# A change to a kernel

A Trainium2 kernel in raw Bass. Each change is traced through the code before it is run; then its result is given, and at the end why.

## The inputs

From the reference program:

~~~python
kernel_name = 'mk_adj_preln_d4_adj_r2_82f669'
~~~

The reference program's inputs, by name, type and shape:

~~~text
x: float32 [8, 1024, 128]
adj: int32 [8, 1024, 1024]
L0_gnn_W: float32 [256, 128]
L0_gnn_b: float32 [128]
L1_gnn_W: float32 [128, 128]
L1_gnn_a: float32 [256, 1]
L2_gnn_W: float32 [128, 128]
L2_gnn_b: float32 [128]
L2_gnn_a: float32 [4, 64]
L3_gnn_W: float32 [128, 128]
L3_gnn_a: float32 [256, 1]
~~~

## The kernel

This version passes the check below. Parts that the changes do not touch are left out, as marked.

~~~python
from contextlib import ExitStack
import concourse.bass as bass
from concourse import mybir
P = 128
F32 = mybir.dt.float32
BF16 = mybir.dt.bfloat16
I32 = mybir.dt.int32
U32 = mybir.dt.uint32
ALU = mybir.AluOpType
ACT = mybir.ActivationFunctionType
AX = mybir.AxisListType
S = 25
EPS = 1e-5
SLOPE = 0.2
RSQRT_SEED = 0x5F3759DF
STEEP = 2.0 ** 100
class Chain:
    def __init__(self, eng, sem):
        self.eng, self.sem, self.n = eng, sem, 0
    def __call__(self, ins):
        self.n += 1
        return ins.then_inc(self.sem, 1)
    def settle(self, n=None):
        self.eng.wait_ge(self.sem, self.n if n is None else n)
    def restart(self):
        self.settle()
        self.eng.sem_clear(self.sem)
        self.n = 0
def graph_layers(nc, x, adj, w0, b0, w1, a1, w2, b2, a2, w3, a3, out):
    B, N, C = x.shape
    T = N // P
    HEADS = [0, 1, a2.shape[0], 1]
    HM = max(HEADS)
    G0 = [0, 0, 1, 1 + HM]
    NG = sum(HEADS)
    GROUPS = [0, 1, 2, 1]
    A0 = [0, 0, T, 3 * T]
    NA = 4 * T
    QUAD = 4
    Q = N // QUAD
    KV = 8 * ((S + 7) // 8)
    SLOTS = 3
    ROWS = N + 1
    CH = 2
    TC = T // CH
    assert C == P and N % P == 0 and T == 8 and HM == 4 and B % 2 == 0
    H0_TURNS = (3, 5)
    def width(layer):
        return C // HEADS[layer] + 1
    def second_group(layer, i):
        if layer != 2 or not -1 <= i < T - 1:
            return []
        return [(HM // 2 + q // T, q % T) for q in range(2 * i + 3 if i >= 0 else 0, min(2 * i + 5, 2 * T))]
    ALONE = T // 2
    def shared(k, t):
        return k != G0[2] or t < ALONE
    def rough_count(k, t):
        return k * T - (k > G0[2]) * (T - ALONE) + t + 1
    NR = rough_count(NG - 1, T - 1)
    LISTS = {
        (1, -1): (3, 2), (1, 0): (4, 3), (1, 3): (5, 4), (2, -1): (6, 5), (2, 8): (7, 6), (3, -1): (None, 7),
        (3, 2): (8, None), (3, 4): (9, 8), (3, 6): (10, 9),
    }
    MAXIMA = {(1, -1): 0, (1, 5): 1, (2, 0): 2, (2, 12): 3, (3, -1): 4, (3, 0): 5, (3, 3): 6, (3, 7): 7}
    TURNS = {(1, -1): 4, (1, 1): 5, (1, 5): 6, (1, 7): 7, (3, 1): 8, (3, 3): 9, (3, 5): 10, (3, 7): 11}
    CODES = {(1, -1): 3, (1, 0): 4, (1, 3): 5, (2, -1): 6, (2, 8): 7, (3, 2): 8, (3, 4): 9, (3, 6): 10}
    HALF_NORMS = ((1, 6), (2, 12))
    EARLY = 3
    def ahead(b, t, more2):
        return [(b + 1 + t // T, t % T)] if t < T or more2 else []
    table = nc.dram_tensor("h0_table", (B * ROWS, C), F32).ap()
    table_v = table.rearrange("(b r) c -> b r c", r=ROWS)
    x_v = x.rearrange("b (t p) c -> b p t c", p=P)
    out_v = out.rearrange("b (t p) c -> b p t c", p=P)
    adj_v = adj.rearrange("b (t p) n -> b t p n", p=P)
    with ExitStack() as ctx:
        def sb(name, shape, dt=F32):
            return ctx.enter_context(nc.sbuf_tensor(name, shape, dt))
        def ps(name, shape, dt=F32):
            return ctx.enter_context(nc.psum_tensor(name, shape, dt))
        def sem(name):
            return ctx.enter_context(nc.semaphore(name))
        ident = sb("ident", [P, P])
        ident_bf = sb("ident_bf", [P, P], BF16)
        ones = sb("ones", [P, P])
# ... lines 86 to 91 left out
        b0_row = sb("b0_row", [1, C])
        wr = [None] + [sb(f"wr{l}", [P, C + 3 * HEADS[l]]) for l in (1, 2, 3)]
        wa1 = [None] + [sb(f"wa1_{l}", [P, HEADS[l], P]) for l in (1, 2, 3)]
        b2_all = sb("b2_all", [P, C + 3 * HM])
        b2_col = sb("b2_col", [P, 1])
# ... lines 97 to 107 left out
        near = sb("near", [P, KV * QUAD])
        index = sb("index", [P, T, KV], U32)
        idle = sb("idle", [1, 2])
        gathered = sb("gathered", [P, SLOTS, S * C])
        agg = sb("agg", [P, T, C])
        x_next = sb("x_next", [P, T, C])
        xc = sb("xc", [P, T, C])
        h = sb("h", [P, T, C])
        hT = sb("hT", [P, N])
        stats = sb("stats", [P, T, 6])
        meanvar_one = sb("meanvar_one", [P, T, 2])
        meanvar = sb("meanvar", [P, B, T, 2])
        var = sb("var", [P, B, T])
        root = sb("root", [P, B, T])
# ... lines 122 to 147 left out
        room = edges[:, :, :, :].bitcast(F32).rearrange("p h t n -> p (h t n)")
        x_all = room[:, 0:B * T * C].rearrange("p (b t c) -> p b t c", b=B, t=T)
        h_all = room[:, B * T * C:2 * B * T * C].rearrange("p (b t c) -> p b t c", b=B, t=T)
        b2_row = aggT[0:1, 2 * P:2 * P + C + 3 * HM]
        w_turned = (hT[:, C:2 * C], hT[:, 2 * C:3 * C])
        ps_mask = ps("ps_mask", [P, T, P], BF16)
        ps_x = ps("ps_x", [P, 2, 512])
        ps_s = ps("ps_s", [P, 2, 512])
        ps_acc = ps("ps_acc", [P, 2, 512])
        ps_small = ps("ps_small", [P, 512])
        ps_code = ps_small[:, 512 - Q:512]
        ps_w = [ps_acc[:, 0, :], ps_acc[:, 1, :]]
        ps_wa = [ps_s[:, 0, :], ps_acc[:, 0, :], ps_acc[:, 1, :]]
        def s1_row(g):
            return (ps_s, ps_x)[g % 2][:, :, :]
        weights_in = sem("weights_in")
        consts_ready = sem("consts_ready")
        diag_ready = sem("diag_ready")
        wprep_ps = sem("wprep_ps")
        wprep_sb = sem("wprep_sb")
        weights_ready = sem("weights_ready")
        all_loaded = [sem("all_loaded0"), sem("all_loaded1")]
        x_loaded = sem("x_loaded")
        h0_loaded = sem("h0_loaded")
        table_stored = sem("table_stored")
        rows_stored = [sem("rows_stored0"), sem("rows_stored1")]
        adj_loaded = sem("adj_loaded")
        gather_done = [sem(f"gather_done{k}") for k in range(SLOTS)]
        chain_done = sem("chain_done")
        adj_cast = sem("adj_cast")
        mask_ps = sem("mask_ps")
        mask_next_ready = sem("mask_next_ready")
        mask_ready = sem("mask_ready")
        codes_ps = sem("codes_ps")
        codes_used = sem("codes_used")
        index_ready = sem("index_ready")
        idle_done = sem("idle_done")
        gather_free = sem("gather_free")
        norm_ready = sem("norm_ready")
        h_ready = sem("h_ready")
        turned_ps = sem("turned_ps")
        turned_sb = sem("turned_sb")
        sage_ps = sem("sage_ps")
        sage_used = sem("sage_used")
        wh_ps = sem("wh_ps")
        wh_sb = sem("wh_sb")
# ... lines 194 to 217 left out
        def _(sp):
            def load(dst, src):
                sp.dma_start(dst, src, allow_slow_non_contiguous=True).then_inc(weights_in, 16)
            def load_adj(b, t):
                if not (isinstance(b, int) and b * T + t == 0):
                    sp.wait_ge(adj_cast, b * T + t)
                sp.dma_start(adj_in[:, :], adj_v[b, t]).then_inc(adj_loaded, 16)
            def table_rows(b):
                return table_v[b, 0:N, :].rearrange("(t p) c -> p t c", p=P)
            def store_half(b, half):
                ts = slice(half * T // 2, (half + 1) * T // 2)
                sp.wait_ge(x_done, 2 * b + half + 1)
                sp.dma_start(out_v[b][:, ts, :], xc[:, ts, :]).then_inc(rows_stored[half], 16)
            def turn(b, more, more2):
                if more:
                    for t in range(EARLY + 3, T + EARLY + 3):
                        if t == T + EARLY - 1:
                            sp.wait_ge(turned_ps, 10 * (b + 1))
                            sp.dma_start(h[:, :, :], table_rows(b + 1)).then_inc(h0_loaded, 16)
                        for at in ahead(b, t, more2):
                            load_adj(*at)
                        if t == T + EARLY + 1:
                            store_half(b, 0)
                        if t == EARLY + 3:
                            sp.wait_ge(sage_used, 2 * b + 2)
                            sp.dma_start(x_next[:, :, :], x_v[b + 1]).then_inc(x_loaded, 16)
                else:
                    store_half(b, 0)
                store_half(b, 1)
            for g in range(2):
                for b in range(g * B // 2, (g + 1) * B // 2):
                    sp.dma_start(x_all[:, b], x_v[b]).then_inc(all_loaded[g], 16)
                if g == 0:
                    load_adj(0, 0)
            sp.wait_ge(consts_ready, 3)
            for half in range(2):
                bs = slice(half * B // 2, (half + 1) * B // 2)
                sp.dma_start(table_v[bs, N, :], aggT[bs, N - C:N]).then_inc(rows_stored[half], 16)
            for t in range(1, 4):
                load_adj(0, t)
            for b in range(B):
                sp.wait_ge(h_ready, T * (b + 1))
                sp.dma_start(table_rows(b), h_all[:, b]).then_inc(table_stored, 16)
            load(w0_sb[:, :, :], w0.rearrange("(s k) o -> k s o", k=P))
            load(b0_row[:, :], b0.rearrange("(a n) -> a n", a=1))
            load(b2_row[:, 0:C], b2.rearrange("(a n) -> a n", a=1))
            load(b2_col[:, :], b2.rearrange("(n a) -> n a", a=1))
            load(wr[1][:, 0:C], w1)
            load(wr[3][:, 0:C], w3)
            load(hT[:, 0:C], w2)
            for l, a in ((1, a1), (3, a3)):
                for s in range(2):
                    load(aggT[:, 2 * l + s:2 * l + s + 1], a[s * C:(s + 1) * C, :])
            D = C // HM
            for s in range(2):
                for g in range(HM):
                    load(aggT[g * D:(g + 1) * D, 16 + s * HM + g:17 + s * HM + g],
                         a2[g, s * D:(s + 1) * D].rearrange("(d a) -> d a", a=1))
            sp.dma_start(x_next[:, :, :], x_v[0]).then_inc(x_loaded, 16)
            sp.wait_ge(table_stored, 16 * B)
            sp.dma_start(h[:, :, :], table_rows(0)).then_inc(h0_loaded, 16)
            for t in range(4, T):
                load_adj(0, t)
            for t in range(EARLY + 3):
                load_adj(1, t)
            with sp.Fori(0, B - 2) as b:
                turn(b, True, True)
            turn(B - 2, True, False)
            turn(B - 1, False, False)
            for half in range(2):
                sp.wait_ge(rows_stored[half], 16 + 16 * B)
        @block.gpsimd
        def _(pool):
            nc.gpsimd.iota(code_base[:, :], pattern=[[-16, Q]], base=16 * Q, channel_multiplier=0,
                           allow_small_or_imprecise_dtypes=True).then_inc(diag_ready, 1)
            nc.gpsimd.memset(idle[:, :], 0.0).then_inc(diag_ready, 1)
            pool.wait_ge(diag_ready, 2)
            pool.wait_ge(consts_ready, 2)
            for m in (ident_bf, ident):
                nc.gpsimd.affine_select(out=m[:, :], in_=m[:, :], compare_op=ALU.not_equal, fill=1.0, base=0,
                                        pattern=[[-1, P]], channel_multiplier=1).then_inc(diag_ready, 1)
            nc.gpsimd.memset(quad_bits[:, :], 0.0).then_inc(diag_ready, 1)
            for k in range(QUAD):
                pool.wait_ge(diag_ready, 5 + k)
                nc.gpsimd.affine_select(out=quad_bits[:, :], in_=quad_bits[:, :], compare_op=ALU.not_equal,
                                        fill=float(8 >> k), base=-k, pattern=[[-QUAD, P // QUAD]],
                                        channel_multiplier=1).then_inc(diag_ready, 1)
            for half in range(2):
                pool.wait_ge(rows_stored[half], 16)
            pool.wait_ge(table_stored, 16 * B)
            with pool.Fori(0, B) as b:
                for t in range(T):
                    pool.wait_ge(index_ready, b * T + t + 1)
                    nc.gpsimd.tensor_tensor(idle[:, 1:2], idle[:, 0:1], idle[:, 0:1], ALU.add)\
                      .then_inc(idle_done, 1)
                    pool.wait_ge(gather_free, 1)
                    pool.wait_ge(gather_free, b * T + t + (t < 2))
                    pool.wait_ge(idle_done, b * T + t + 1)
                    for k in range(S):
                        nc.gpsimd.indirect_dma_start(
                            out=gathered[:, t % SLOTS, k * C:(k + 1) * C], out_offset=None, in_=table,
                            in_offset=bass.IndirectOffsetOnAxis(ap=index[:, t, k:k + 1], axis=0),
                        ).then_inc(gather_done[t % SLOTS], 16)
        @block.vector
        def _(dve):
            step = Chain(dve, chain_done)
            def row_stats(src, t):
                step(nc.vector.bn_stats(out=stats[:, t, :], in_=src[:, t, :]))
            def invert(bs, ts=slice(0, T)):
                v, r, q = var[:, bs, ts], rstd[:, bs, ts], root[:, bs, ts]
                step(nc.vector.tensor_scalar(v, meanvar[:, bs, ts, 1], EPS, None, ALU.add))
                step.settle()
                step(nc.vector.tensor_scalar(q.bitcast(I32), v.bitcast(I32), 1, None, ALU.logical_shift_right))
                step.settle()
                step(nc.vector.tensor_scalar(r.bitcast(I32), q.bitcast(I32), -1.0, float(RSQRT_SEED),
                                             ALU.mult, ALU.add))
                step.settle()
                for _ in range(3):
                    step(nc.vector.tensor_tensor(q, r, r, ALU.mult))
                    step.settle()
                    step(nc.vector.scalar_tensor_tensor(out=q, in0=q, scalar=-0.5, in1=v,
                                                        op0=ALU.mult, op1=ALU.mult))
                    step.settle()
                    step(nc.vector.scalar_tensor_tensor(out=r, in0=q, scalar=1.5, in1=r,
                                                        op0=ALU.add, op1=ALU.mult))
                    step.settle()
                nc.vector.scalar_tensor_tensor(out=shift[:, bs, ts], in0=meanvar[:, bs, ts, 0], scalar=-1.0, in1=r,
                                               op0=ALU.mult, op1=ALU.mult).then_inc(norm_ready, 1)
            def norm(tiles):
                step.settle()
                for t in tiles:
                    step(nc.vector.bn_aggr(out=meanvar[:, 0, t, :], in_=stats[:, t, :]))
                step.settle()
                invert(slice(0, 1), slice(tiles[0], tiles[-1] + 1))
            def largest(*pairs):
                done = [step.n for _ in pairs]
# ... lines 354 to 365 left out
            def list_parts(quads_of, neighbours_of):
                pairs = []
                step.settle()
                if neighbours_of:
                    b, t = neighbours_of
                    dve.wait_ge(codes_used, b * T + t + 1)
                    step(nc.vector.tensor_scalar(quad_up[:, :], top_int[:, :], 4, None, ALU.logical_shift_right))
                    up_done = step.n
                    step(nc.vector.tensor_tensor(
                        bits[:, :, :], top_int[:, :].unsqueeze(2).to_broadcast([P, KV, QUAD]),
                        bit_of[:, :].unsqueeze(1).to_broadcast([P, KV, QUAD]), ALU.bitwise_and))
                    near_v = near[:, :].rearrange("p (k q) -> p k q", q=QUAD)
                    step.settle(up_done)
                    step(nc.vector.scalar_tensor_tensor(
                        out=near_v, in0=quad_up[:, :].unsqueeze(2).to_broadcast([P, KV, QUAD]), scalar=float(QUAD),
                        in1=place[:, :].unsqueeze(1).to_broadcast([P, KV, QUAD]), op0=ALU.mult, op1=ALU.subtract))
                    near_done = step.n
                if quads_of:
                    b, t = quads_of
                    dve.wait_ge(codes_ps, b * T + t + 1)
                    step(nc.vector.scalar_tensor_tensor(out=codes[:, :], in0=ps_code, scalar=0.0,
                                                        in1=code_base[:, :], op0=ALU.is_gt, op1=ALU.mult))
                    pairs.append((codes, top))
                if neighbours_of:
                    step.settle(near_done)
                    step(nc.vector.scalar_tensor_tensor(out=near_v, in0=bits[:, :, :], scalar=0.0, in1=near_v,
                                                        op0=ALU.is_gt, op1=ALU.mult))
                    pairs.append((near, top_near))
                if quads_of:
                    step.settle(step.n - (1 if neighbours_of else 0))
                    step(nc.vector.tensor_tensor(codes[:, :], codes[:, :], ps_code, ALU.add))
                largest(*pairs)
                if quads_of:
                    nc.vector.tensor_copy(top_int[:, :], top[:, :]).then_inc(codes_used, 1)
                if neighbours_of:
                    t = neighbours_of[1]
                    nc.vector.tensor_scalar(index[:, t, :], top_near[:, :], -1.0, first_row[:, 0:1],
                                            ALU.mult, ALU.add).then_inc(index_ready, 1)
            def next_rows():
                step.settle()
                step(nc.vector.tensor_scalar(first_row[:, :], first_row[:, :], float(ROWS), None, ALU.add))
                step.settle()
            def take_maximum(b, t):
                of_slot = len(range(t % SLOTS, T, SLOTS))
                dve.wait_ge(gather_done[t % SLOTS], b * (16 * S * of_slot) + 16 * S * (t // SLOTS + 1))
                nc.vector.tensor_reduce(agg[:, t, :], gathered[:, t % SLOTS, :].rearrange("p (k c) -> p c k", k=S),
                                        AX.X, ALU.max).then_inc(gather_free, 1)
            def beside(b, layer, i, more2):
                if (layer, i) in MAXIMA:
                    take_maximum(b + 1, MAXIMA[layer, i])
                if (layer, i) in LISTS:
                    quads_of, neighbours_of = ([] if t is None else ahead(b, t, more2) for t in LISTS[layer, i])
                    if LISTS[layer, i][1] == T and neighbours_of:
                        next_rows()
                    if quads_of or neighbours_of:
                        list_parts(*(at[0] if at else None for at in (quads_of, neighbours_of)))
            def attention(b, layer, more, more2):
                H, D1 = HEADS[layer], width(layer)
                D = D1 - 1
                HT = T * H
# ... lines 426 to 429 left out
                def small(tile):
                    return tile[:, 0:HT].rearrange("p (t h) -> p t h", h=H)
                def mark_edges(g, tiles):
                    k = G0[layer] + g
                    for t in tiles:
                        dve.wait_ge(rough_ready, b * NR + rough_count(k, t if shared(k, t) else ALONE - 1))
                        if shared(k, t):
                            ins = nc.vector.tensor_tensor(edges[:, g, t, :], edges[:, g, t, :], mask[:, t, :], ALU.min)
                        else:
                            ins = nc.vector.scalar_tensor_tensor(
                                out=edges[:, g, t, :], in0=s1_row(k).rearrange("p a n -> p (a n)"),
                                scalar=minus_s2[:, t, g:g + 1], in1=mask[:, t, :],
                                op0=ALU.is_gt, op1=ALU.mult)
                        ins.then_inc(edges_ready, 1)
                dve.wait_ge(wh_sb, b * 24 + 8 * layer)
                if layer == 2:
                    step(nc.vector.tensor_tensor(wh[:, :, :], wh[:, :, :],
                                                 b2_all[:, :].unsqueeze(1).to_broadcast([P, T, C + 3 * H]), ALU.add))
                    step.settle()
                nc.vector.tensor_reduce(top_s2[:, 0:H], s2.rearrange("p t h -> p h t"), AX.X, ALU.max)\
                  .then_inc(top_ready, 1)
                nc.vector.tensor_scalar(small(s2_steep), minus_s2, -STEEP, None, ALU.mult).then_inc(steep_ready, 1)
                dve.wait_ge(top_turned, m + 1)
                step(nc.vector.tensor_reduce(top_row[0:H, :], ps_small[0:H, 0:P], AX.X, ALU.max))
                step.settle()
                nc.vector.tensor_scalar(top_diag[0:H, 0:H], ident[0:H, 0:H], top_row[0:H, 0:1], None, ALU.mult)\
                  .then_inc(top_diag_ready, 1)
                dve.wait_ge(top_spread, m + 1)
                step(nc.vector.tensor_copy(top_all[:, 0:H], ps_small[:, 0:H]))
                step.settle()
# ... lines 460 to 462 left out
                step.settle()
                nc.vector.tensor_scalar(t_neg[:, 0:HT], t_all[:, 0:HT], 0.0, None, ALU.min).then_inc(exp_in_ready, 1)
                nc.vector.tensor_scalar(t_pos[:, 0:HT], t_all[:, 0:HT], 0.0, None, ALU.max).then_inc(exp_in_ready, 1)
                dve.wait_ge(exp_ready, 2 * m + 1)
                step(nc.vector.tensor_scalar(f2n[:, 0:HT], f2[:, 0:HT], -1.0, None, ALU.mult))
                step.settle()
                cv = cols[:, 0:HT * 2 * D1].rearrange("p (t h s d) -> p t h s d", h=H, s=2, d=D1)
                whv = wh[:, :, 0:C].rearrange("p t (h d) -> p t h d", d=D)
                W = TC * H * 2 * D1
# ... lines 472 to 485 left out
                for c in range(CH):
                    dve.wait_ge(hi_ready, b * (3 * CH) + CH * (layer - 1) + c + 1)
                    nc.vector.tensor_tensor(cols[:, c * W:(c + 1) * W], cols[:, c * W:(c + 1) * W],
                                            part[:, 0, c * W:(c + 1) * W], ALU.subtract).then_inc(rest_ready, 1)
                if layer == 2:
                    mark_edges(0, range(0, 1))
                for c in range(CH):
                    dve.wait_ge(mid_ready, b * (3 * CH) + CH * (layer - 1) + c + 1)
                    dve.wait_ge(rest_ready, b * (3 * CH) + CH * (layer - 1) + c + 1)
                    step(nc.vector.tensor_tensor(part[:, 2, c * W:(c + 1) * W], cols[:, c * W:(c + 1) * W],
                                                 part[:, 1, c * W:(c + 1) * W], ALU.subtract))
                    step.settle()
                    nc.vector.tensor_scalar(
                        npart[:, :, c * W // 2:(c + 1) * W // 2].rearrange("p k (q d) -> p k q d", d=D1),
                        part[:, :, c * W:(c + 1) * W].rearrange("p k (q s d) -> p k q s d", s=2, d=D1)[:, :, :, 1, :],
                        -1.0, None, ALU.mult).then_inc(nparts_ready, 1)
                mark_edges(0, range(int(layer == 2), T))
                HG = H // GROUPS[layer]
                for g in range(1, HG):
                    mark_edges(g, range(T))
                for i in range(GROUPS[layer] * T):
# ... lines 507 to 515 left out
                    n = b * NA + A0[layer] + i
                    dve.wait_ge(acc_used, n + 1)
                    step.settle()
                    if layer == 3 and i == T // 2 + 1:
                        dve.wait_ge(x_done, 2 * b + 1)
                    pair = halves[:, i % 4 - 1:i % 4 + 1, :, 0:HG * D1]
                    nc.vector.tensor_tensor(numer[:, :, 0:HG * D1], pair[:, :, 0, :], pair[:, :, 1, :], ALU.add)\
                      .then_inc(pairs_used, 1)
                    dve.wait_ge(pairs_used, b * (NA // 2) + (A0[layer] + i + 1) // 2)
                    nv = numer[:, :, 0:HG * D1].rearrange("p k (h d) -> p k h d", d=D1)
                    step(nc.vector.reciprocal(rden[:, :, 0:HG], nv[:, :, :, D]))
# ... lines 527 to 538 left out
                    else:
                        for k in range(2):
                            for g in range(HG):
                                xs = xc[:, t - 1 + k, (g0 + g) * D:(g0 + g + 1) * D]
                                ins = nc.vector.scalar_tensor_tensor(
                                    out=xs, in0=numer[:, k, g * D1:g * D1 + D], scalar=rden[:, k, g:g + 1], in1=xs,
                                    op0=ALU.mult, op1=ALU.add)
                                if layer == 3 and k and i % (T // 2) == T // 2 - 1:
                                    ins.then_inc(x_done, 1)
# ... lines 548 to 555 left out
            def add_elu(b, pair):
                dve.wait_ge(elu_ready, b * (T // 2) + pair + 1)
                step.settle()
                xs = xc[:, 2 * pair:2 * pair + 2, :]
                step(nc.vector.scalar_tensor_tensor(out=xs, in0=y_neg[:, :, :], scalar=-1.0, in1=xs,
                                                    op0=ALU.add, op1=ALU.add))
                step.settle()
                for k in range(2):
                    row_stats(xc, 2 * pair + k)
            def turn(b, more, more2):
                dve.wait_ge(x_loaded, b * 16 + 16)
                for half in range(2):
                    tiles = range(half * 4, half * 4 + 4)
                    ts = slice(half * 4, half * 4 + 4)
                    dve.wait_ge(sage_ps, 2 * b + half + 1)
                    dve.wait_ge(rows_stored[half], b * 16 + 16)
                    nc.vector.scalar_tensor_tensor(
                        out=xc[:, ts, :], in0=ps_s[:, half, :].rearrange("p (t c) -> p t c", c=C), scalar=0.0,
                        in1=x_next[:, ts, :], op0=ALU.max, op1=ALU.add).then_inc(sage_used, 1)
                    dve.wait_ge(sage_used, 2 * b + half + 1)
                    for t in tiles:
                        row_stats(xc, t)
                    norm(tiles)
                for layer in (1, 2, 3):
                    if layer > 1:
                        norm(range(T // 2, T))
                    if more:
                        beside(b, layer, -1, more2)
                    attention(b, layer, more, more2)
            nc.vector.memset(ident[:, :], 0.0).then_inc(consts_ready, 1)
            nc.vector.memset(ident_bf[:, :], 0.0).then_inc(consts_ready, 1)
            nc.vector.memset(aggT[:, 16:N], 0.0).then_inc(consts_ready, 1)
            nc.vector.memset(first_row[:, :], float(N)).then_inc(gather_free, 2)
            step(nc.vector.memset(ones[:, :], 1.0))
            for k in range(QUAD):
                step(nc.vector.memset(bit_of[:, k:k + 1], 8 >> k))
                step(nc.vector.memset(place[:, k:k + 1], float(k)))
            step.restart()
            for g in range(2):
                dve.wait_ge(all_loaded[g], 16 * (B // 2))
                with dve.Fori(g * B // 2, (g + 1) * B // 2) as b:
                    for t in range(T):
                        step(nc.vector.bn_stats(out=stats[:, t, :], in_=x_all[:, b, t, :]))
                    step.settle()
                    for t in range(T):
                        step(nc.vector.bn_aggr(out=meanvar_one[:, t, :], in_=stats[:, t, :]))
                    step.settle()
                    step(nc.vector.tensor_copy(meanvar[:, b, :, :], meanvar_one[:, :, :]))
                    step.restart()
                invert(slice(g * B // 2, (g + 1) * B // 2))
                step.restart()
            dve.wait_ge(diag_ready, 1)
            dve.wait_ge(gather_free, 2)
            list_parts((0, 0), None)
            list_parts((0, 1), (0, 0))
            for n, l in enumerate((1, 3, 2)):
                H = HEADS[l]
                if l == 2:
                    dve.wait_ge(wprep_ps, 5)
                    step(nc.vector.tensor_copy(wr[2][:, 0:C], ps_x[:, 0, 0:C]))
                    step(nc.vector.tensor_copy(b2_row[:, C:C + 2 * H], ps_wa[2][0:1, 64:64 + 2 * H]))
                    step.settle()
                    nc.vector.scalar_tensor_tensor(
                        out=b2_row[:, C + 2 * H:C + 3 * H], in0=b2_row[:, C:C + H], scalar=-1.0,
                        in1=b2_row[:, C + H:C + 2 * H], op0=ALU.mult, op1=ALU.subtract).then_inc(wprep_sb, 1)
                    dve.wait_ge(wprep_ps, 6)
                    step(nc.vector.tensor_copy(b2_all[:, :], ps_x[:, 1, 0:C + 3 * H]))
                else:
                    dve.wait_ge(wprep_ps, 2 * n + 1)
                    nc.vector.tensor_copy(w_turned[n], ps_x[:, n, 0:C]).then_inc(wprep_sb, 1)
                    dve.wait_ge(wprep_ps, 2 * n + 2)
                step(nc.vector.tensor_copy(wr[l][:, C:C + 2 * H], ps_wa[n][:, 0:2 * H]))
                step(nc.vector.tensor_scalar(wr[l][:, C + 2 * H:C + 3 * H], ps_wa[n][:, H:2 * H],
                                             -1.0, None, ALU.mult))
                step.settle()
                for g in range(H):
                    nc.vector.tensor_scalar(wa1[l][:, g, :], ones[:, :], wr[l][:, C + g:C + g + 1], None,
                                            ALU.mult).then_inc(weights_ready, 1)
            for t in range(2, 4):
# ... lines 635 to 644 left out
            take_maximum(0, T - 1)
            step.restart()
            with dve.Fori(0, B - 2) as b:
                turn(b, True, True)
                step.restart()
            turn(B - 2, True, False)
            turn(B - 1, False, False)
        @block.scalar
        def _(act):
            def norm(src, dst, k, tiles):
                for t in tiles:
                    nc.scalar.activation(dst[:, t, :], src[:, t, :], ACT.Relu, bias=shift[:, k, t:t + 1],
                                         scale=rstd[:, k, t:t + 1]).then_inc(h_ready, 1)
            def cast_mask(b, t):
                n = b * T + t
                act.wait_ge(adj_loaded, b * (16 * T) + 16 * (t + 1))
                if not (isinstance(b, int) and n == 0):
                    act.wait_ge(mask_ps, n)
                nc.scalar.activation(adj_bf[:, :], adj_in[:, :], ACT.Copy).then_inc(adj_cast, 1)
            def keep_mask(b, t):
                act.wait_ge(mask_ps, b * T + t + 1)
                if not (isinstance(b, int) and b == 0):
                    act.wait_ge(mask_ready, (b - 1) * T + t + 1)
                nc.scalar.activation(mask_next[:, :, t * P:(t + 1) * P], ps_mask[:, :, :], ACT.Copy)\
                  .then_inc(mask_next_ready, 1)
            def keep_and_cast(b, t, more2):
                for at in ahead(b, t, more2):
                    keep_mask(*at)
                for at in ahead(b, t + 1, more2):
                    cast_mask(*at)
            def bring_forward(b, t):
                nc.scalar.activation(mask[:, :, t * P:(t + 1) * P], mask_next[:, :, t * P:(t + 1) * P], ACT.Copy)\
                  .then_inc(mask_ready, 1)
            def keep_turned(b, s, half, dst):
                act.wait_ge(turned_ps, b * 10 + 2 * s + half + 1)
                nc.scalar.activation(dst[:, half * 512:(half + 1) * 512], ps_x[:, half, :], ACT.Copy)\
                  .then_inc(turned_sb, 1)
            def rough_edges(b, k, tiles):
                layer = max(l for l in (1, 2, 3) if k >= G0[l])
                g = k - G0[layer]
                act.wait_ge(s1_ps, b * NG + k + 1)
                for t in tiles:
                    at = t * HEADS[layer] + g
                    nc.scalar.activation(edges[:, g, t, :], s1_row(k).rearrange("p a n -> p (a n)"), ACT.Relu,
                                         bias=s2_steep[:, at:at + 1], scale=STEEP).then_inc(rough_ready, 1)
            def attention(b, layer):
                H, D1 = HEADS[layer], width(layer)
                HT = T * H
                W = TC * H * 2 * D1
                if layer == 1:
                    act.wait_ge(norm_ready, b * 6 + 3)
                    norm(xc, h, 0, range(T // 2))
                keep_turned(b, layer + 1, 0, hT)
                act.wait_ge(norm_ready, b * 6 + 2 * layer + 2)
                norm(xc, h, 0, range(T // 2, T))
                keep_turned(b, layer + 1, 1, hT)
                for t in range(T):
                    act.wait_ge(wh_ps, b * 24 + 8 * (layer - 1) + t + 1)
                    nc.scalar.activation(wh[:, t, 0:C + 3 * H], ps_w[t % 2][:, 0:C + 3 * H], ACT.Copy)\
                      .then_inc(wh_sb, 1)
                act.wait_ge(steep_ready, b * 3 + layer)
                act.wait_ge(exp_in_ready, b * 6 + 2 * layer)
                nc.scalar.activation(f1[:, 0:HT], s2_rel[:, 0:HT], ACT.Exp)
                nc.scalar.activation(f2[:, 0:HT], s2_rel[:, 0:HT], ACT.Exp, scale=SLOPE)\
                  .then_inc(exp_ready, 1)
                for c in range(CH):
                    act.wait_ge(cols_ready, b * (3 * CH) + CH * (layer - 1) + c + 1)
                    nc.scalar.activation(part[:, 0, c * W:(c + 1) * W], cols[:, c * W:(c + 1) * W], ACT.Copy)\
                      .then_inc(hi_ready, 1)
# ... lines 714 to 716 left out
                for c in range(CH):
                    act.wait_ge(rest_ready, b * (3 * CH) + CH * (layer - 1) + c + 1)
                    nc.scalar.activation(part[:, 1, c * W:(c + 1) * W], cols[:, c * W:(c + 1) * W], ACT.Copy)\
                      .then_inc(mid_ready, 1)
# ... lines 721 to 725 left out
            def scale_halves(b, layer, i):
                H, D1 = HEADS[layer], width(layer)
                HG = H // GROUPS[layer]
                t, g0 = i % T, i // T * HG
                act.wait_ge(acc_ready, b * NA + A0[layer] + i + 1)
                if i >= 4 and i % 2 == 0:
                    act.wait_ge(pairs_used, b * (NA // 2) + (A0[layer] + i) // 2 - 1)
                acc = ps_acc[:, i % 2, 0:2 * HG * D1].rearrange("p (h s d) -> p h s d", h=HG, s=2)
                for g in range(HG):
# ... lines 735 to 739 left out
            def elu_exp(b, pair):
                act.wait_ge(y_neg_ready, b * (T // 2) + pair + 1)
                nc.scalar.activation(y_neg[:, :, :], y_neg[:, :, :], ACT.Exp).then_inc(elu_ready, 1)
            def turn(b, more, more2):
                keep_turned(b, 1, 1, aggT)
                for layer in (1, 2, 3):
                    for i in range(-1, GROUPS[layer] * T):
# ... lines 747 to 752 left out
                            rough_edges(b, G0[2] + g, [j])
                        scale_halves(b, layer, i)
                        if layer == 1 and i > 1 and i % 2:
                            elu_exp(b, i // 2 - 1)
                        if (layer, i - 1) in HALF_NORMS:
                            act.wait_ge(norm_ready, b * 6 + 2 * layer + 3)
                            norm(xc, h, 0, range(T // 2))
                        if more and layer == 3:
                            if i == 0:
                                act.wait_ge(mask_next_ready, b * T + 2 * T)
                            bring_forward(b + 1, i)
                            if i in H0_TURNS:
                                keep_turned(b + 1, 0, H0_TURNS.index(i), hT)
                    if layer == 1:
                        elu_exp(b, T // 2 - 1)
                if more:
                    keep_turned(b + 1, 1, 0, aggT)
            cast_mask(0, 0)
            for t in range(2):
                keep_mask(0, t)
                cast_mask(0, t + 1)
            for g in range(2):
                act.wait_ge(norm_ready, g + 1)
                with act.Fori(g * B // 2, (g + 1) * B // 2) as b:
                    norm(x_all[:, b], h_all[:, b], b, range(T))
            for t in range(2, T):
                keep_mask(0, t)
                cast_mask((t + 1) // T, (t + 1) % T)
            act.wait_ge(mask_next_ready, T)
            for t in range(T):
                bring_forward(0, t)
            for half in range(2):
                keep_turned(0, 0, half, hT)
            keep_mask(1, 0)
            cast_mask(1, 1)
            keep_turned(0, 1, 0, aggT)
            for t in range(1, EARLY + 1):
                keep_mask(1, t)
                cast_mask(1, t + 1)
            with act.Fori(0, B - 2) as b:
                turn(b, True, True)
            turn(B - 2, True, False)
            turn(B - 1, False, False)
        @block.tensor
        def _(pe):
            def turn_mask(b, t):
                n = b * T + t
                pe.wait_ge(adj_cast, n + 1)
                if not (isinstance(b, int) and n == 0):
                    pe.wait_ge(mask_next_ready, n)
                for j in range(T):
                    ins = nc.tensor.transpose(ps_mask[:, j, :], adj_bf[:, j * P:(j + 1) * P], ident_bf[:, :])
                ins.then_inc(mask_ps, 1)
            def make_codes(b, t):
                n = b * T + t
                pe.wait_ge(mask_next_ready, n + 1)
                if not (isinstance(b, int) and n == 0):
                    pe.wait_ge(codes_used, n)
                for j in range(T):
                    ins = nc.tensor.matmul(ps_code[:, j * (P // QUAD):(j + 1) * (P // QUAD)],
                                           mask_next[:, j, t * P:(t + 1) * P], quad_bits[:, :],
                                           start=True, stop=True)
                ins.then_inc(codes_ps, 1)
            def turn_features(b, s, half, src, norms=None):
                if s:
                    pe.wait_ge(turned_sb, b * 10 + 2 * s + half - 1)
                for t in range(4 * half, 4 * half + 4):
                    if norms is not None:
                        pe.wait_ge(h_ready, norms + t + 1)
                    ins = nc.tensor.transpose(ps_x[:, half, t % 4 * P:(t % 4 + 1) * P], src[:, t, :], ident[:, :])
                ins.then_inc(turned_ps, 1)
            def turn_early(b, k):
                if k == 0:
                    pe.wait_ge(h0_loaded, b * 16 + 16)
                if k == 2:
                    pe.wait_ge(gather_free, b * T + T // 2 + 2)
                turn_features(b, k // 2, k % 2, (h, h, agg)[k])
            def sage_part(s, t, src, stop):
                o = ps_s[:, t // 4, t % 4 * P:(t % 4 + 1) * P]
                return nc.tensor.matmul(o, src[:, t * P:(t + 1) * P], w0_sb[:, s, :], start=False, stop=stop,
                                        skip_group_check=True)
            def sage_bias():
                for t in range(T):
                    nc.tensor.matmul(ps_s[:, t // 4, t % 4 * P:(t % 4 + 1) * P], ones[0:1, :], b0_row[:, :],
                                     start=(t % 4 == 0), stop=False, skip_group_check=True)
            def sage_h(b):
                pe.wait_ge(turned_sb, b * 10 + 2)
                for t in range(T):
                    sage_part(0, t, hT, stop=False)
            def sage(b):
                pe.wait_ge(gather_free, b * T + T + 2)
                turn_features(b, 1, 1, agg)
                for half in range(2):
                    pe.wait_ge(turned_sb, b * 10 + 3 + half)
                    for t in range(4 * half, 4 * half + 4):
                        ins = sage_part(1, t, aggT, stop=(t % 4 == 3))
                    ins.then_inc(sage_ps, 1)
            def beside(b, layer, i, more2):
                if (layer, i) in CODES:
                    if i == 0:
                        pe.wait_ge(exp_in_ready, b * 6 + 2 * layer)
                    for at in ahead(b, CODES[layer, i], more2):
                        make_codes(*at)
                if (layer, i) in TURNS:
                    for at in ahead(b, TURNS[layer, i], more2):
                        turn_mask(*at)
            def attention(b, layer, more, more2):
                H, D1 = HEADS[layer], width(layer)
                m = b * 3 + (layer - 1)
                WW = C + 3 * H
                def spread_s1(g):
                    k = G0[layer] + g
                    for half in range(2):
                        ins = nc.tensor.matmul(s1_row(k)[:, half, :], wa1[layer][:, g, :],
                                               hT[:, half * 512:(half + 1) * 512], start=True, stop=True)
                    ins.then_inc(s1_ps, 1)
# ... lines 869 to 895 left out
                WJ = 2 * H * D1
                HG = H // GROUPS[layer]
# ... lines 898 to 925 left out
            def turn(b, more, more2):
                sage(b)
                for layer in (1, 2, 3):
                    if more:
                        beside(b, layer, -1, more2)
                    attention(b, layer, more, more2)
                if more:
                    turn_early(b + 1, 2)
                    sage_h(b + 1)
# ... lines 935 to 971 left out
_INS = ['x', 'adj', 'L0_gnn_W', 'L0_gnn_b', 'L1_gnn_W', 'L1_gnn_a', 'L2_gnn_W', 'L2_gnn_b', 'L2_gnn_a', 'L3_gnn_W',
        'L3_gnn_a']
_OUTS = [((8, 1024, 128), 'float32')]
def kernel(**inputs):
# ... lines 976 to 981 left out
    for name in _INS:
        a = _np.ascontiguousarray(inputs[name])
        arrays[f"in_{name}_dram"] = a
        args.append(nc.dram_tensor(f"in_{name}_dram", a.shape, _mybir.dt.from_np(a.dtype), kind="ExternalInput").ap())
    for i, (shape, dtype) in enumerate(_OUTS):
        dt = _mybir.dt.from_np(_np.dtype(dtype))
        args.append(nc.dram_tensor(f"out_{i}_dram", shape, dt, kind="ExternalOutput").ap())
# ... lines 989 to 993 left out
~~~

## The check

Each version is built for the chip and then run in the instruction-level simulator with its race detector on. The run must end, and the outputs must be finite and agree with the reference within bounds. A version can fail by a data race, a semaphore race, a deadlock, NaN or inf, wrong values, a read of memory that it has not written, or a refusal by the build. The simulator fills memory that was never written with NaN and refuses most reads of bytes that still belong to an earlier tile. The race detector takes semaphore waits and drains, with what follows from them, as order. Queue order serves between TensorE's matmuls and transposes, except in the row-tile case below; on another engine it does not order a compute instruction's write after an earlier compute instruction's read, whatever the distance. It also counts as data races, when nothing orders them, two engines on one PSUM bank and 32-partition quadrant, reads included; two matmuls from different row tiles of one tiling mode into one bank and quadrant; and two Pool instructions in which different Q7 cores both read or both write the same 16 partitions, the cores being counted from each operand's start partition. A wait on an engine's compute instruction covers its earlier compute instructions. Most reads of SBUF or PSUM bytes last written under another tensor's name are refused, padding included.

## Change 1, to the kernel above

~~~diff
--- before.py
+++ after.py
@@ -61,7 +61,7 @@
         (1, -1): (3, 2), (1, 0): (4, 3), (1, 3): (5, 4), (2, -1): (6, 5), (2, 8): (7, 6), (3, -1): (None, 7),
         (3, 2): (8, None), (3, 4): (9, 8), (3, 6): (10, 9),
     }
-    MAXIMA = {(1, -1): 0, (1, 5): 1, (2, 0): 2, (2, 12): 3, (3, -1): 4, (3, 0): 5, (3, 3): 6, (3, 7): 7}
+    MAXIMA = {(1, -1): 0, (1, 5): 1, (2, 0): 2, (2, 9): 3, (3, -1): 4, (3, 0): 5, (3, 3): 6, (3, 7): 7}
     TURNS = {(1, -1): 4, (1, 1): 5, (1, 5): 6, (1, 7): 7, (3, 1): 8, (3, 3): 9, (3, 5): 10, (3, 7): 11}
     CODES = {(1, -1): 3, (1, 0): 4, (1, 3): 5, (2, -1): 6, (2, 8): 7, (3, 2): 8, (3, 4): 9, (3, 6): 10}
     HALF_NORMS = ((1, 6), (2, 12))
@@ -166,10 +166,10 @@
         wprep_ps = sem("wprep_ps")
         wprep_sb = sem("wprep_sb")
         weights_ready = sem("weights_ready")
-        all_loaded = [sem("all_loaded0"), sem("all_loaded1")]
+        all_loaded = [sem("first_loaded"), sem("others_loaded")]
         x_loaded = sem("x_loaded")
         h0_loaded = sem("h0_loaded")
-        table_stored = sem("table_stored")
+        table_stored = [sem("first_stored"), sem("others_stored")]
         rows_stored = [sem("rows_stored0"), sem("rows_stored1")]
         adj_loaded = sem("adj_loaded")
         gather_done = [sem(f"gather_done{k}") for k in range(SLOTS)]
@@ -244,20 +244,23 @@
                 else:
                     store_half(b, 0)
                 store_half(b, 1)
-            for g in range(2):
-                for b in range(g * B // 2, (g + 1) * B // 2):
-                    sp.dma_start(x_all[:, b], x_v[b]).then_inc(all_loaded[g], 16)
-                if g == 0:
+            def store_table(b):
+                sp.wait_ge(h_ready, T * (b + 1))
+                sp.dma_start(table_rows(b), h_all[:, b]).then_inc(table_stored[min(b, 1)], 16)
+            for b in range(B):
+                sp.dma_start(x_all[:, b], x_v[b]).then_inc(all_loaded[min(b, 1)], 16)
+                if b == 0:
                     load_adj(0, 0)
             sp.wait_ge(consts_ready, 3)
             for half in range(2):
                 bs = slice(half * B // 2, (half + 1) * B // 2)
                 sp.dma_start(table_v[bs, N, :], aggT[bs, N - C:N]).then_inc(rows_stored[half], 16)
-            for t in range(1, 4):
-                load_adj(0, t)
-            for b in range(B):
-                sp.wait_ge(h_ready, T * (b + 1))
-                sp.dma_start(table_rows(b), h_all[:, b]).then_inc(table_stored, 16)
+            load_adj(0, 1)
+            store_table(0)
+            load_adj(0, 2)
+            load_adj(0, 3)
+            for b in range(1, B):
+                store_table(b)
             load(w0_sb[:, :, :], w0.rearrange("(s k) o -> k s o", k=P))
             load(b0_row[:, :], b0.rearrange("(a n) -> a n", a=1))
             load(b2_row[:, 0:C], b2.rearrange("(a n) -> a n", a=1))
@@ -274,7 +277,7 @@
                     load(aggT[g * D:(g + 1) * D, 16 + s * HM + g:17 + s * HM + g],
                          a2[g, s * D:(s + 1) * D].rearrange("(d a) -> d a", a=1))
             sp.dma_start(x_next[:, :, :], x_v[0]).then_inc(x_loaded, 16)
-            sp.wait_ge(table_stored, 16 * B)
+            sp.wait_ge(table_stored[0], 16)
             sp.dma_start(h[:, :, :], table_rows(0)).then_inc(h0_loaded, 16)
             for t in range(4, T):
                 load_adj(0, t)
@@ -302,22 +305,27 @@
                 nc.gpsimd.affine_select(out=quad_bits[:, :], in_=quad_bits[:, :], compare_op=ALU.not_equal,
                                         fill=float(8 >> k), base=-k, pattern=[[-QUAD, P // QUAD]],
                                         channel_multiplier=1).then_inc(diag_ready, 1)
+            def gather(b, t, rows):
+                pool.wait_ge(index_ready, b * T + t + 1)
+                nc.gpsimd.tensor_tensor(idle[:, 1:2], idle[:, 0:1], idle[:, 0:1], ALU.add)\
+                  .then_inc(idle_done, 1)
+                pool.wait_ge(gather_free, 1)
+                pool.wait_ge(gather_free, b * T + t + (t < 2))
+                pool.wait_ge(idle_done, b * T + t + 1)
+                for k in range(S):
+                    nc.gpsimd.indirect_dma_start(
+                        out=gathered[:, t % SLOTS, k * C:(k + 1) * C], out_offset=None, in_=rows,
+                        in_offset=bass.IndirectOffsetOnAxis(ap=index[:, t, k:k + 1], axis=0),
+                    ).then_inc(gather_done[t % SLOTS], 16)
             for half in range(2):
                 pool.wait_ge(rows_stored[half], 16)
-            pool.wait_ge(table_stored, 16 * B)
-            with pool.Fori(0, B) as b:
+            pool.wait_ge(table_stored[0], 16)
+            for t in range(T):
+                gather(0, t, table[0:ROWS, :])
+            pool.wait_ge(table_stored[1], 16 * (B - 1))
+            with pool.Fori(1, B) as b:
                 for t in range(T):
-                    pool.wait_ge(index_ready, b * T + t + 1)
-                    nc.gpsimd.tensor_tensor(idle[:, 1:2], idle[:, 0:1], idle[:, 0:1], ALU.add)\
-                      .then_inc(idle_done, 1)
-                    pool.wait_ge(gather_free, 1)
-                    pool.wait_ge(gather_free, b * T + t + (t < 2))
-                    pool.wait_ge(idle_done, b * T + t + 1)
-                    for k in range(S):
-                        nc.gpsimd.indirect_dma_start(
-                            out=gathered[:, t % SLOTS, k * C:(k + 1) * C], out_offset=None, in_=table,
-                            in_offset=bass.IndirectOffsetOnAxis(ap=index[:, t, k:k + 1], axis=0),
-                        ).then_inc(gather_done[t % SLOTS], 16)
+                    gather(b, t, table)
         @block.vector
         def _(dve):
             step = Chain(dve, chain_done)
@@ -590,24 +598,28 @@
             for k in range(QUAD):
                 step(nc.vector.memset(bit_of[:, k:k + 1], 8 >> k))
                 step(nc.vector.memset(place[:, k:k + 1], float(k)))
-            step.restart()
-            for g in range(2):
-                dve.wait_ge(all_loaded[g], 16 * (B // 2))
-                with dve.Fori(g * B // 2, (g + 1) * B // 2) as b:
-                    for t in range(T):
-                        step(nc.vector.bn_stats(out=stats[:, t, :], in_=x_all[:, b, t, :]))
-                    step.settle()
-                    for t in range(T):
-                        step(nc.vector.bn_aggr(out=meanvar_one[:, t, :], in_=stats[:, t, :]))
-                    step.settle()
-                    step(nc.vector.tensor_copy(meanvar[:, b, :, :], meanvar_one[:, :, :]))
-                    step.restart()
-                invert(slice(g * B // 2, (g + 1) * B // 2))
-                step.restart()
+            def table_stats(b):
+                for t in range(T):
+                    step(nc.vector.bn_stats(out=stats[:, t, :], in_=x_all[:, b, t, :]))
+                step.settle()
+                for t in range(T):
+                    step(nc.vector.bn_aggr(out=meanvar_one[:, t, :], in_=stats[:, t, :]))
+                step.settle()
+                step(nc.vector.tensor_copy(meanvar[:, b, :, :], meanvar_one[:, :, :]))
+                step.settle()
+            dve.wait_ge(all_loaded[0], 16)
+            table_stats(0)
+            invert(slice(0, 1))
             dve.wait_ge(diag_ready, 1)
             dve.wait_ge(gather_free, 2)
             list_parts((0, 0), None)
             list_parts((0, 1), (0, 0))
+            dve.wait_ge(all_loaded[1], 16 * (B - 1))
+            step.restart()
+            with dve.Fori(1, B) as b:
+                table_stats(b)
+                step.restart()
+            invert(slice(1, B))
             for n, l in enumerate((1, 3, 2)):
                 H = HEADS[l]
                 if l == 2:
@@ -771,10 +783,11 @@
             for t in range(2):
                 keep_mask(0, t)
                 cast_mask(0, t + 1)
-            for g in range(2):
-                act.wait_ge(norm_ready, g + 1)
-                with act.Fori(g * B // 2, (g + 1) * B // 2) as b:
-                    norm(x_all[:, b], h_all[:, b], b, range(T))
+            act.wait_ge(norm_ready, 1)
+            norm(x_all[:, 0], h_all[:, 0], 0, range(T))
+            act.wait_ge(norm_ready, 2)
+            with act.Fori(1, B) as b:
+                norm(x_all[:, b], h_all[:, b], b, range(T))
             for t in range(2, T):
                 keep_mask(0, t)
                 cast_mask((t + 1) // T, (t + 1) % T)
~~~

### Trace

1. The diff, hunk by hunk.
 - `MAXIMA`: the maximum of t=3 moves from (2, 12) to (2, 9). Touches `gathered`, `agg`, `gather_free`, `gather_done[0]`.
 - Semaphores: `all_loaded` is renamed, `table_stored` becomes a pair.
 - SP: batch 0 of `x_all` counts on `all_loaded[0]`, the rest on `all_loaded[1]`. `store_table` is new. The prologue order becomes `load_adj(0, 1)`, `store_table(0)`, `load_adj(0, 2)`, `load_adj(0, 3)`, then the other stores. The load of `h` waits `table_stored[0]` only.
 - Pool: `gather` helper, with batch 0 unrolled on `table[0:ROWS, :]` and the rest in `Fori(1, B)`.
 - DVE: statistics of batch 0, `invert(slice(0, 1))`, two `list_parts`, then statistics for 1..7 and `invert(slice(1, B))`.
 - ACT: `norm` for batch 0 after `norm_ready` 1, the others after `norm_ready` 2.

2. Maximum at (2, 9). `take_maximum(b + 1, 3)` uses slot 0 with `of_slot` = len(0, 3, 6) = 3 and waits `b * 1200 + 400 * 2` for that batch. Gather t=3 waits `gather_free` at `b * 8 + 3`, which the maximum of t=0 supplies: 2 from the memset plus 8b+1. That maximum sits at (1, -1), earlier. The list of t=3 comes from `LISTS[(1, 0)] = (4, 3)`, also earlier. The maxima keep their order 0..7, so neither wait depends on a later DVE instruction. Closed.

3. Loads of `x_all`. With B=8, `all_loaded[0]` ends at 16 and DVE waits 16. `all_loaded[1]` receives 7·16 = 112 and DVE waits `16 * (B - 1)` = 112. Each wait asks for its semaphore's full total, so no partial mix of DMA increments can satisfy it. Closed.

4. Pool's batch 0. Do its indices stay inside `table[0:ROWS, :]`? `first_row` is N=1024, and `index` is `-top_near + first_row`, so the largest index is 1024, the last of 1025 rows. The rows come from `table_stored[0]` at 16 and `rows_stored[half]` at 16. Stores for b≥1 write other rows than the slice. The later loop waits 112 on `table_stored[1]` before reading all of `table`. Closed.

5. DVE chain. The prologue memsets, `table_stats(0)`, `invert` and two lists run with Python counts. `step.restart()` sets n to 0 before the `Fori`, and the body ends in `step.restart()`, so each of the 7 trips begins at 0. `norm_ready` is incremented by each `invert`, giving 1 and then 2. Closed.

6. DVE before `norm_ready` 2. `list_parts((0, 1), ...)` needs `codes_ps` 2. `make_codes(0, 1)` needs `mask_next_ready` 2 from `keep_mask(0, 1)`, which ACT issues before any `norm`, and `codes_used` 1 from the first list. The PE prologue that calls it is left out, so only these printed waits can be followed; they name nothing produced by the second norm.

7. SP's new order against ACT's. In SP:
 `load_adj(0, 1)`
 `store_table(0)`
 `load_adj(0, 2)`
 where `store_table(0)` begins `sp.wait_ge(h_ready, T * (b + 1))`, which is `h_ready` ≥ 8. Who supplies those eight increments, and what must that engine pass first?

8. `h_ready` is incremented in ACT's `norm`. The first call in the prologue is `norm(x_all[:, 0], h_all[:, 0], 0, range(T))`. ACT's order before it is:
 `cast_mask(0, 0)`
 t=0: `keep_mask(0, 0)`, `cast_mask(0, 1)`
 t=1: `keep_mask(0, 1)`, `cast_mask(0, 2)`
 `act.wait_ge(norm_ready, 1)`
 then the norm.

9. `cast_mask(b, t)` begins `act.wait_ge(adj_loaded, b * (16 * T) + 16 * (t + 1))`. The values are 16 for t=0, 32 for t=1 and 48 for t=2.

10. `adj_loaded` by hand. `load_adj(0, 0)` inside the `x_all` loop at b=0 gives 16. SP then passes `consts_ready` 3, since DVE's three opening memsets wait for nothing, and issues the two row stores. `load_adj(0, 1)` waits `adj_cast` 1, met by `cast_mask(0, 0)`, and gives 32. The third increment comes from `load_adj(0, 2)`, placed after `store_table(0)`.

11. So SP waits `h_ready` ≥ 8 with `adj_loaded` at 32, while ACT stands in `cast_mask(0, 2)` waiting for 48 with `h_ready` at 0. Could ACT overtake that wait? The Trainium skill states that ScalarE's queue is strict FIFO and that each engine has its own instruction stream; a wait in that stream holds what follows. Could SP overtake its own? The DMA notes of the Trainium skill place a DMA's semaphore wait on the issuing sequencer before dispatch, so `load_adj(0, 2)` is not issued.

12. Another source for either count? `adj_loaded` is incremented in `load_adj`, which the printed streams call only on SP. `h_ready` is incremented only in ACT's `norm`, and the printed calls in `attention` and `turn` lie after the prologue. Parts of those two are left out, but they too are reached only later. The old order `for t in range(1, 4): load_adj(0, t)` put the third load, needing only `adj_cast` 2, and the fourth, needing `adj_cast` 3, ahead of every store that waits on `h_ready`. The new order closes a cycle: SP's store, ACT's norm, ACT's third cast, SP's third load.

13. Does DVE or PE break it? DVE reaches `invert(slice(0, 1))` and gives `norm_ready` 1, which ACT never gets to test. PE's third mask needs `adj_cast` 3, stuck at 2. Pool waits for `table_stored[0]` at 16, and that store is never issued. Nothing there feeds `adj_loaded` or `h_ready`.

14. Other ACT changes: `norm` for b=1..7 after `norm_ready` 2 reads `rstd` and `shift` written by `invert(slice(1, B))`, so that order holds. The early `h` load reads batch 0's rows only, covered by `table_stored[0]`. Neither offers an earlier fault.

15. Weighing: counts, slices and chain restarts hold in the printed lines. The cycle of steps 7 to 12 involves fixed program order on two engines and is met on every schedule, in the prologue, before any gather. The forecast is a deadlock, with SP at `h_ready` ≥ 8 and ACT at `adj_loaded` ≥ 48.

Verdict before the run: it deadlocks (chance of passing: 2 in 100).

### Result

The version deadlocked.

~~~text
DeadlockException: Deadlock detected!
simulate(): machine quiescent with 43 timeline(s) still parked — deadlock:
  core 0 I-1834: parked on SemWait { wait: SyncWait { sync_type: semaphore, id: 103, ant_name: Some("wprep_ps"), wait_mode: sem_ge_imm, wait_value: Some(1), wait_reg: None }, receive_overhead_ns: 7 }
  core 0 I-289: parked on SemWait { wait: SyncWait { sync_type: semaphore, id: 110, ant_name: Some("first_stored"), wait_mode: sem_ge_imm, wait_value: Some(16), wait_reg: None }, receive_overhead_ns: 8 }
  core 0 I-5005: parked on SemWait { wait: SyncWait { sync_type: semaphore, id: 114, ant_name: Some("adj_loaded"), wait_mode: sem_ge_imm, wait_value: Some(48), wait_reg: None }, receive_overhead_ns: 4 }
[cut]
~~~

## Trying a fix

Steps 7 to 12 found it: `adj_loaded` 48 is the parked wait of `cast_mask(0, 2)`, and `first_stored` 16 is a consumer of the store SP never issues. The third adjacency load must precede `store_table(0)`; the fourth may stay behind it.

~~~diff
--- before.py
+++ after.py
@@ -257,6 +257,6 @@
                 sp.dma_start(table_v[bs, N, :], aggT[bs, N - C:N]).then_inc(rows_stored[half], 16)
             load_adj(0, 1)
+            load_adj(0, 2)
             store_table(0)
-            load_adj(0, 2)
             load_adj(0, 3)
             for b in range(1, B):
~~~

`load_adj(0, 2)` needs only `adj_cast` 2, which precedes ACT's first norm, so `adj_loaded` reaches 48 and the cycle opens. The parked `wprep_ps` 1 suggests that DVE has already passed both lists and inverts. The remaining risk is a hidden race: later stores from `h_all` share room with `edges`. Pool's `table_stored[1]` wait, batch 1's first maximum and `steep_ready` should order them before the edge writes. Chance of passing: 88 in 100.

The patched version passed the check.

The run confirms that the swap cures the deadlock and shows no race over `h_all` and `edges`; the patched version was not run on a chip. The forecast's ordering through `steep_ready` and its reading of `wprep_ps` rest partly on left-out lines. The patch gives up only the place of `store_table(0)` ahead of the third load. The store now also follows the wait for `adj_cast` 2, which asks for nothing new: the norm that the store waits for comes after `adj_cast` 3 in ACT's stream. The rest of the change stays.

## Why change 1 failed

The deciding rule is from the code: each stream waits in program order for an increment placed behind the other's wait. Before the change the loop `for t in range(1, 4)` issued its three loads ahead of every store that waits on `h_ready`. A chip would hang too (not run): the Trainium skill's debugging guide names unsatisfiable semaphore waits as a cause of hangs.

The trace in hindsight. Steps 7 to 12 decided it, and they hold. Step 13 foresaw Pool's wait for batch 0's store.

Steps 2, 6, 12 and 13 touched left-out code: the call of `beside` at (2, 9), the PE prologue, and parts of `attention` and `turn`. The patched version still has the (2, 9) move, the split semaphores and the unrolled gather, and it passed, so in the simulator they do no harm together; none was run alone. The `wprep_ps` wait, likely on DVE, suggests that DVE got past both `list_parts` calls, as step 6 expected.

Step 14 checked the early load of `h` only for the rows it reads. The old wait in front of that load had also held SP until every store from `h_all`, which shares `room` with `edges`, was done. In the printed lines Pool's wait on `table_stored[1]`, followed by batch 1's first maximum on DVE, takes over that order.

To carry over. When an instruction with a wait is moved ahead of others in one engine's stream, follow back everything that must happen before the wait is released, through other engines too, and check that none of it needs an instruction that now stands behind the wait.
